# A change to a kernel

A Trainium2 kernel in raw Bass. Each change is traced through the code before it is run; then its result is given, and at the end why.

## The inputs

The reference program's inputs, by name, type and shape:

~~~text
x: float32 [16, 128, 256]
ctx_1024: float32 [16, 128, 256]
mask_1x1xSxS2_ik0: int32 [1, 1, 128, 128]
mask_BxS2_bk0: bool [16, 128]
L0_xattn_wq_w: float32 [256, 256]
L0_xattn_wq_b: float32 [256]
L0_xattn_wk_w: float32 [256, 256]
L0_xattn_wk_b: float32 [256]
L0_xattn_wv_w: float32 [256, 256]
L0_xattn_wv_b: float32 [256]
L0_xattn_out_w: float32 [256, 256]
L0_xattn_out_b: float32 [256]
L0_ffn_w_gate: float32 [8, 256]
L0_ffn_w1: float32 [8, 256, 128]
L0_ffn_w2: float32 [8, 128, 256]
L0_ffn_w3: float32 [8, 256, 128]
L0_ffn_sw1: float32 [256, 256]
L0_ffn_sw2: float32 [256, 256]
L0_ffn_sw3: float32 [256, 256]
L0_ffn_expert_bias: float32 [8]
L1_ffn_router_kernel_DE: float32 [256, 8]
L1_ffn_kernel_gating_EDF: float32 [8, 256, 512]
L1_ffn_kernel_up_EDF: float32 [8, 256, 512]
L1_ffn_kernel_down_EFD: float32 [8, 512, 256]
L2_xattn_Wq: float32 [256, 256]
L2_xattn_bq: float32 [256]
L2_xattn_Wk: float32 [256, 256]
L2_xattn_bk: float32 [256]
L2_xattn_Wv: float32 [256, 256]
L2_xattn_bv: float32 [256]
L2_xattn_Wo: float32 [256, 256]
L2_xattn_bo: float32 [256]
L2_ffn_kernel: float32 [256, 256]
L2_ffn_bias: float32 [256]
L2_ffn_a: float32 [256, 16]
L2_ffn_b: float32 [16, 256]
L3_xattn_Wk1: float32 [256, 256]
L3_xattn_Wq1: float32 [256, 256]
L3_xattn_Wv1: float32 [256, 256]
L3_xattn_Wk2: float32 [256, 256]
L3_xattn_Wq2: float32 [256, 256]
L3_xattn_Wv2: float32 [256, 256]
L3_xattn_W1: float32 [256, 256]
L3_xattn_b1: float32 [256]
L3_xattn_W2: float32 [256, 256]
L3_xattn_b2: float32 [256]
L3_xattn_gamma: float32 [256]
L3_xattn_beta: float32 [256]
L3_ffn_gate_w: float32 [8, 256]
L3_ffn_w1: float32 [8, 1024, 256]
L3_ffn_w2: float32 [8, 256, 1024]
L3_ffn_w3: float32 [8, 1024, 256]
~~~

## The kernel

This version passes the check below. Parts that the changes do not touch are left out, as marked.

~~~python
from contextlib import ExitStack
import concourse.bass as bass
from concourse import mybir
P = 128
TILES = 16
T = 4
GROUPS = TILES // T
STREAMS = 2
TS = T // STREAMS
FIRST = TILES - T
D = 256
KC = D // P
H = 16
HD = D // H
# ... lines 15 to 21 stand in the diff
HID0 = 128
E0 = 10
PAIR = E0 // 2 - 1
VW = HD + 1
HIDS = {1: 512, 3: 1024}
# ... lines 27 to 33 left out
ALU = mybir.AluOpType
ACT = mybir.ActivationFunctionType
AX = mybir.AxisListType.X
# ... lines 37 to 43 stand in the diff
    def __init__(self):
# ... lines 45 to 51 stand in the diff
                b = ACC[self.acc % len(ACC)]
                self.acc += 1
            else:
                b = RING[self.ring % len(RING)]
                self.ring += 1
            table[key] = (b, self.done[b], per[b])
            per[b] += 1
        plan = {key: (b, base, per[b], k) for key, (b, base, k) in table.items()}
        for b in range(8):
            self.done[b] += turns * per[b]
        return plan
def job(plan, key, turn):
    b, base, per, k = plan[key]
    return b, turn * per + (base + k + 1)
class Waits:
    def __init__(self, engine):
        self.engine = engine
        self.plan = None
    def at_least(self, sem, plan, key, turn, more):
# ... lines 71 to 74 left out
        if self.had.get(b, -1) < base + k + more:
            self.had[b] = base + k + more
            self.engine.wait_ge(sem[b], n + more)
        return b
STEPS = {"phase1": 160, "routed": 1, "layer1": 96, "phase3": 133, "last": 16}
def build(nc, ins, out):
    x_in, ctx_in, mask_qk, mask_bk = ins["x"], ins["ctx"], ins["mask_qk"], ins["mask_bk"]
    bp = BankPlan()
# ... lines 83 to 96 left out
    for i in range(T + 3):
        if i < T:
            ffn_steps.append(("up", i))
        if 2 <= i < T + 2:
            ffn_steps.append(("hT", i - 2))
        if i >= 3:
            ffn_steps.append(("down", i - 3))
    for s, i in ffn_steps:
        k1.append(("acc", "y", i) if s == "down" else (s, i))
    l1_keys = [("xT3", 0), ("xT3", 1), ("lg1",), ("rk",)]
    j1 = bp.phase(k1, 1)
    k1f = []
    for key in k1:
        if key == ("xT1", 0):
            k1f += l1_keys[0:3]
        k1f.append(key)
        if key == ("lg",):
            k1f.append(("rk",))
    jf = bp.phase(k1f, GROUPS - 1)
    jr0 = bp.phase([("cnt",), ("gt",)], 1)
# ... lines 117 to 146 stand in the diff
                  ("xT7",)):
        for u in range(STREAMS):
            k3 += [(n, u) for n in names]
    front3 = [(n, u) for u in range(STREAMS) for n in ("cT", "k2", "v2")]
    j3f = bp.phase(front3, 1)
# ... lines 152 to 160 stand in the diff
            return ctx.enter_context(nc.sbuf_tensor(name, shape, dt))
        sems = {}
        def sem(name):
            if name not in sems:
                sems[name] = ctx.enter_context(nc.semaphore(name))
            return sems[name]
        bank = [ctx.enter_context(nc.psum_tensor(f"bank{b}", [P, 512], F32)) for b in range(8)]
        bank_full = [sem(f"bank_full{b}") for b in range(8)]
        bank_empty = [sem(f"bank_empty{b}") for b in range(8)]
        xs_dram = nc.dram_tensor("expert_rows_in", ((SPARE + 1) * SLOT, D), F32, kind="Internal").ap()
        ys_dram = nc.dram_tensor("expert_rows_out", ((SPARE + 1) * SLOT, D), F32, kind="Internal").ap()
        X = sb("x_stream", [P, TILES * D])
        ident = sb("ident", [P, P])
# ... lines 174 to 198 left out
        BIG = sb("work", [P, 12288])
# ... lines 200 to 215 left out
        xT = sb("norm_cols", [P, KC, T * P])
        AO = sb("att_rows", [P, T, D])
        aT = sb("att_cols", [P, KC, T * P])
        V0 = sb("v_rows", [P, T, H, VW])
        SCORE_BIAS = sb("score_bias", [P, H, P])
        EXTRA = sb("extra", [P, 3072])
# ... lines 222 to 246 left out
        tile_e = sb("tile_expert", [1, MOE_TILES], I32)
# ... lines 248 to 260 left out
        WB = [BIG[:, 6144 * u:6144 * (u + 1)] for u in range(2)]
# ... lines 262 to 264 left out
        S16 = EXTRA[:, 0:1024].rearrange("p (t h k) -> p t h k", t=T, h=H)
        S16b = EXTRA[:, 1024:2048].rearrange("p (t h k) -> p t h k", t=T, h=H)
        O16 = EXTRA[:, 2048:3072].rearrange("p (t n) -> p t n", t=T)
# ... lines 268 to 272 left out
        GT = BIG[:, 3712:4224]
        SGR = BIG[:, 4224:5248].rearrange("p (t k n) -> p t k n", t=T, k=2)
        HR = BIG[:, 5248:6272].rearrange("p (a n) -> p a n", a=2 * T)
# ... lines 276 to 286 stand in the diff
        V4 = BIG[:, 2048:3072].rearrange("p (t n) -> p t n", t=T)
        V3 = BIG[:, 3072:4096].rearrange("p (t n) -> p t n", t=T)
        k4T = BIG[:, 4096:5120].rearrange("p (c n) -> p c n", c=KC)
# ... lines 290 to 296 left out
        YA = [buf[:, 0:2 * T * D].rearrange("p (a n) -> p a n", n=D) for buf in (EXTRA, BIG)]
# ... lines 298 to 303 left out
        def per_tile(ps, n=D):
            return ps[:, 0:TS * n].rearrange("p (t n) -> p t n", t=TS)
        xstream = lambda g, u: X[:, ds((T * g + TS * u) * D, TS * D)]
        KM = EXTRA[:, 2048:2048 + T * P]
        dist_i = AO[:, 2, 0:P].bitcast(I32)
        flat_i = AO[:, 3, 0:2 * TILES].bitcast(I32)
        DIST = AO[:, 0, 0:P]
        NEG = AO[:, 1, 0:P]
        xg = lambda g, t: X[:, ds((T * g + t) * D, D)]
        xgroup = lambda g: X[:, ds(g * T * D, T * D)].rearrange("p (t n) -> p t n", t=T)
# ... lines 314 to 322 left out
                  (row_bias[:, :, :].rearrange("p a n -> p (a n)"), ins["row_bias"].partition_broadcast(P)),
                  (col_bias[:, :, :], ins["col_bias"])]
# ... lines 325 to 331 stand in the diff
            nk = PAIRBLK[k]
            q = NA[:, t, :].rearrange("p (h d) -> p h d", h=H)
# ... lines 334 to 341 left out
        def _(sp):
            def load_x(g, name):
                sp.dma_start(xgroup(g), x_in[ds(g * T, T), :, :].rearrange("t p n -> p t n")).then_inc(sem(name), 16)
# ... lines 345 to 356 left out
            for i in range(zrows.shape[0]):
                sp.dma_start(zrows[i, :, :].rearrange("p (r d) -> p r d", d=D), rep(ZERO[:, :], ZCHUNK)).then_inc(sem("lists_zeroed"), 16)
            def ctx_loads():
                b, n = job(j1, ("cT", 1), 0)
                sp.wait_ge(bank_full[b], n + 1)
                sp.dma_start(CG[:, :, :], ctx_in[T:2 * T, :, :].rearrange("t p n -> p t n")).then_inc(sem("ctx_loaded"), 16)
                with sp.Fori(1, GROUPS - 1) as g:
                    b, n = job(jf, ("cT", 1), g)
                    sp.wait_ge(bank_full[b], n)
                    sp.dma_start(CG[:, :, :], ctx_in[ds((g + 1) * T, T), :, :].rearrange("t p n -> p t n")).then_inc(sem("ctx_loaded"), 16)
                    sp.wait_ge(sem("normed_l1"), 2 * g)
                    sp.dma_start(CG2[:, :, :], ctx_in[ds(g * T, T), :, :].rearrange("t p n -> p t n")).then_inc(sem("ctx2_loaded"), 16)
                    sp.wait_ge(sem("rows_sent"), 16 * 2 * T * g)
                    sp.sem_inc(sem("norm_rows_free"), 1)
# ... lines 371 to 374 left out
                sp.sem_inc(sem("norm_rows_free"), 1)
                for i in range(yrows.shape[0]):
                    sp.dma_start(yrows[i, :, :].rearrange("p (r d) -> p r d", d=D), rep(ZERO[:, :], ZCHUNK)).then_inc(sem("results_zeroed"), 16)
# ... lines 378 to 425 stand in the diff
            experts(1)
            b, n = job(j3f, ("cT", 1), 0)
            sp.wait_ge(bank_full[b], n + 1)
            sp.dma_start(CG[:, :, :], ctx_in[T:2 * T, :, :].rearrange("t p n -> p t n")).then_inc(sem("ctx_loaded"), 16)
            with sp.Fori(0, GROUPS - 2) as i:
                b, n = job(j3, ("cT", 1), i)
                sp.wait_ge(bank_full[b], n + 1)
                sp.dma_start(CG[:, :, :], ctx_in[ds((i + 2) * T, T), :, :].rearrange("t p n -> p t n")).then_inc(sem("ctx_loaded"), 16)
                sp.wait_ge(sem("rows_sent"), 16 * 2 * T * (i + (GROUPS + 1)))
                sp.sem_inc(sem("norm_rows_free"), 1)
            sp.wait_ge(sem("rows_sent"), 16 * 2 * T * (2 * GROUPS - 1))
            sp.sem_inc(sem("norm_rows_free"), 1)
            sp.wait_ge(sem("tiles_planned"), 2)
            experts(3)
            with sp.Fori(0, GROUPS) as g:
                sp.wait_ge(sem("x_final"), PRIMED + g + 1)
                sp.dma_start(out[ds(g * T, T), :, :].rearrange("t p n -> p t n"), xgroup(g)).then_inc(sem("out_stored"), 16)
            sp.wait_ge(sem("out_stored"), 16 * GROUPS)
        @block.tensor
        def _(pe):
            empties = Waits(pe)
            def fill(plan, g, key):
                b = empties.at_least(bank_empty, plan, key, g, 0)
                return bank[b], b
            def ready(plan, g, key):
                empties.at_least(bank_empty, plan, key, g, 1)
            def mm(o, l, r, a=True, z=True):
                return pe.matmul(o, l, r, start=a, stop=z)
            def turn_rows(plan, g, name, rows):
                for c in range(KC):
# ... lines 456 to 458 left out
                    m.then_inc(bank_full[b], 1)
            def cols(plan, g, name, w, src):
                for m in range(KC):
# ... lines 462 to 464 left out
                    last.then_inc(bank_full[b], 1)
            def rows2(plan, g, name, w, src):
                for a in range(2):
# ... lines 468 to 472 left out
                    last.then_inc(bank_full[b], 1)
            def rows1(plan, g, name, w, src):
                for t in range(T):
# ... lines 476 to 478 left out
                    last.then_inc(bank_full[b], 1)
            def logits(plan, g, name, w, src=xT):
# ... lines 481 to 484 left out
                last.then_inc(bank_full[b], 1)
            def list_ranks(plan, g, turn):
# ... lines 487 to 493 left out
                last.then_inc(bank_full[b], 1)
# ... lines 495 to 500 left out
            def phase1(plan, turn, g, prev):
# ... lines 502 to 514 left out
                for a, i in att_order:
                    t, m, u, w = i // 2, i % 2, i % KB, i % SB
                    if a == "s":
                        pe.wait_ge(sem("k_heads"), UNITS * g + (i + 1))
                        for j in range(2):
                            ps, b = fill(plan, turn, ("s", i, j))
                            mm(ps[:, :].rearrange("p (h k) -> p h k", h=4), qT[:, m, t * P:(t + 1) * P],
                               Kb[:, u, 4 * j:4 * j + 4, :]).then_inc(bank_full[b], 1)
                    elif a == "p":
                        pe.wait_ge(sem("probs"), UNITS * g + (i + 1))
                        for j in range(2):
# ... lines 526 to 528 left out
                            last.then_inc(bank_full[b], 1)
                    else:
# ... lines 531 to 537 left out
                        if m == 1:
                            last.then_inc(bank_full[b_o], 1)
# ... lines 540 to 555 left out
                for s, i in ffn_steps:
                    t, p = i, PAIR
                    if s == "up":
# ... lines 559 to 561 left out
                        last.then_inc(bank_full[b], 1)
                    elif s == "hT":
# ... lines 564 to 567 left out
                        last.then_inc(bank_full[b], 1)
                    else:
# ... lines 570 to 574 left out
                        last.then_inc(bank_full[b], 1)
            def routed_start():
                pe.wait_ge(sem("choices_counted"), 1)
                ps, b = fill(jr0, 0, ("cnt",))
                mm(ps[:, 0:E], ones[:, :], SEL[:, 0, :]).then_inc(bank_full[b], 1)
# ... lines 580 to 585 left out
                last.then_inc(bank_full[b], 1)
                ready(jr0, 0, ("gt",))
            def routed(g):
                pe.wait_ge(sem("pairs_built"), g + 1)
                ps, b = fill(jr, g, ("ow",))
                for t in range(T):
                    last = pe.transpose(ps[:, t * P:(t + 1) * P], OWS[:, t, :], ident[:, :])
                last.then_inc(bank_full[b], 1)
                ready(jr, g, ("ow",))
                for t in range(T):
                    ps, b = fill(jr, g, ("gu", t))
                    mm(ps[:, :], OWT[:, t, :], GT).then_inc(bank_full[b], 1)
                ps, b = fill(jr, g, ("hs",))
                for t in range(T):
                    ready(jr, g, ("gu", t))
                    for k in range(2):
                        last = mm(ps[:, 0:64], HR[:, 2 * t + k, :], OHS[:, 2 * t + k, :], t == 0 and k == 0, t == T - 1 and k == 1)
                last.then_inc(bank_full[b], 1)
            def routed_end():
                ready(jr, GROUPS - 1, ("hs",))
                ps, b = fill(jr1, 0, ("dn",))
# ... lines 607 to 648 stand in the diff
                    for c in range(KC):
                        for t in range(TS):
                            last = pe.transpose(ps[:, (c * TS + t) * P:(c * TS + t + 1) * P], rows[:, u * TS + t, c * P:(c + 1) * P], ident[:, :])
                    last.then_inc(bank_full[b], 1)
                    ready(plan, turn, (name, u))
                def project(name, u, w, src):
                    ps, b = fill(plan, turn, (name, u))
                    for m in range(KC):
                        for c in range(KC):
                            last = mm(ps[:, m * TS * P:(m + 1) * TS * P], w[:, c, m * P:(m + 1) * P], cols_of(src, u)[:, c, :], c == 0, c == KC - 1)
                    last.then_inc(bank_full[b], 1)
                def project_rows(name, u, w, src):
                    ps, b = fill(plan, turn, (name, u))
                    for t in range(TS):
                        for c in range(KC):
                            last = mm(ps[:, t * D:(t + 1) * D], cols_of(src, u)[:, c, t * P:(t + 1) * P], w[:, c, :], c == 0, c == KC - 1)
                    last.then_inc(bank_full[b], 1)
                def scores(name, u, q, k):
# ... lines 667 to 670 left out
                    last.then_inc(bank_full[b], 1)
                def attend(i, u, pname, oname, v):
# ... lines 673 to 676 left out
                    last.then_inc(bank_full[b], 1)
# ... lines 678 to 681 left out
                    last.then_inc(bank_full[b], 1)
# ... lines 683 to 755 left out
                if following is not None:
# ... lines 757 to 759 left out
            for m in range(KC):
                ps, b = fill(pre, 0, ("wab", m))
                mm(ps[:, 0:D], LORA_A[:, m * P:(m + 1) * P], LORA_B[:, :]).then_inc(bank_full[b], 1)
            pe.wait_ge(sem("w0_loaded"), 16 * len(W0))
            phase1(j1, 0, 0, None)
            with pe.Fori(0, GROUPS - 1) as n:
                phase1(jf, n, n + 1, n)
            routed_start()
            with pe.Fori(0, GROUPS) as g:
                routed(g)
            routed_end()
# ... lines 771 to 779 stand in the diff
            with pe.Fori(0, GROUPS - 1) as g:
                phase3(j3, g, g, g + 1)
            phase3(j3e, 0, GROUPS - 1, None)
            all_experts(3)
        @block.scalar
        def _(act):
            fulls = Waits(act)
            def full(plan, g, key):
                b = fulls.at_least(bank_full, plan, key, g, 1)
                return bank[b], b
            def copy_cols(plan, g, name, dst, bias=None):
                for m in range(KC):
                    ps, b = full(plan, g, (name, m))
                    if bias is None:
                        act.activation(dst[:, m, :], ps[:, :], ACT.Copy).then_inc(bank_empty[b], 1)
                    else:
                        act.activation(dst[:, m, :], ps[:, :], ACT.Identity, bias=col_bias[:, bias, m:m + 1]).then_inc(bank_empty[b], 1)
            def phase1(plan, turn, g, prev):
# ... lines 798 to 803 left out
                for n in range(UNITS + 2):
# ... lines 805 to 810 left out
                    if n >= 2:
                        i = n - 2
                        for j in range(2):
                            ps, b = full(plan, turn, ("p", i, j))
                            act.activation(PT[:, i % KB, 4 * j:4 * j + 4, :], ps[:, :].rearrange("p (h k) -> p h k", h=4), ACT.Copy).then_inc(bank_empty[b], 1)
# ... lines 816 to 824 left out
                for i in range(T + 2):
                    if i < T:
                        t, p = i, PAIR
                        ps, b = full(plan, turn, ("up", i))
# ... lines 829 to 831 left out
                    if i >= 2:
                        ps, b = full(plan, turn, ("hT", i - 2))
                        act.activation(HT0[:, (i - 2) % 3, :], ps[:, 0:256], ACT.Copy).then_inc(bank_empty[b], 1)
            def routed(g):
                ps, b = full(jr, g, ("ow",))
                act.activation(OWT, ps[:, :].rearrange("p (t n) -> p t n", t=T), ACT.Copy).then_inc(bank_empty[b], 1)
# ... lines 838 to 840 left out
            def exps16(g):
                act.wait_ge(sem("shifted16"), g + 1)
                act.activation(EXTRA[:, 1024:2048], EXTRA[:, 1024:2048], ACT.Exp).then_inc(sem("probs16"), 1)
            def router_exps(turn):
                act.wait_ge(sem("router_in"), 2 * turn + 1)
# ... lines 846 to 862 stand in the diff
                    act.activation(dst, per_chunk(ps), ACT.Copy).then_inc(bank_empty[b], 1)
                def biased(name, u, dst, bias):
# ... lines 865 to 871 left out
                def turned_probs(name):
                    for u in streams:
                        ps, b = full(plan, turn, (name, u))
                        act.activation(tiles(PT2, u), per_tile(ps, P), ACT.Copy).then_inc(bank_empty[b], 1)
# ... lines 876 to 898 left out
                for u in streams:
                    ps, b = full(plan, turn, ("v3", u))
                    act.activation(tiles(V3, u), per_tile(ps), ACT.Copy).then_inc(bank_empty[b], 1)
# ... lines 902 to 909 left out
                for u in streams:
                    copy("nT", u, cols_of(xT, u))
                if following is not None:
                    front()
                for u in streams:
                    copy("xT7", u, cols_of(xT, u))
# ... lines 916 to 918 left out
            with act.Fori(0, GROUPS - 1) as n:
                phase1(jf, n, n + 1, n)
            with act.Fori(0, GROUPS) as g:
                routed(g)
            exps16(GROUPS - 1)
# ... lines 924 to 932 stand in the diff
                phase3(j3, g, g, g + 1)
            phase3(j3e, 0, GROUPS - 1, None)
            all_experts(3)
        @block.vector
        def _(dve):
# ... lines 938 to 945 left out
            def alone():
                dve.sem_inc(sem("dve_passed"), 1)
            def enter(turn, per):
                turn_of[0], step[1], step[2] = turn, per, 0
            def leave(turns):
# ... lines 951 to 954 left out
            def full(plan, g, key):
                b = fulls.at_least(bank_full, plan, key, g, 1)
                return bank[b], b
            def evacuated(plan, g, key):
                empties.at_least(bank_empty, plan, key, g, 1)
            def tt(o, a, b, op):
                return dve.tensor_tensor(o, a, b, op)
# ... lines 962 to 1001 left out
            def phase1(plan, turn, g, prev):
# ... lines 1003 to 1030 left out
                def norm_out(t):
# ... lines 1032 to 1036 left out
                    tt(AO[:, t, :].rearrange("p (h d) -> p h d", h=H), o[:, :, 0:HD], bc(r, HD), ALU.mult).then_inc(bank_empty[b], 1)
# ... lines 1038 to 1094 left out
                for i in range(T):
                    ps, b = full(plan, turn, ("up", i))
                    dve.wait_ge(sem("silu_rows"), T * g + (i + 1))
                    pair = ps[:, :].rearrange("p (a n) -> p a n", a=2)
# ... lines 1099 to 1106 left out
            def routed_start():
# ... lines 1108 to 1121 left out
                count, begin, end = small[:, 1, 0:E], small[:, 2, 0:E], small[:, 3, 0:E]
                before = cmpa[:, 0:E * E].rearrange("p (i j) -> p i j", i=E)
# ... lines 1124 to 1138 left out
            def routed(g):
# ... lines 1140 to 1143 left out
                tt(OWS.rearrange("p t (k n) -> p (t k) n", k=2), OHS, bc(WV[:, ds(g * 2 * T, 2 * T)], E * E), ALU.mult).then_inc(sem("pairs_built"), 1)
# ... lines 1145 to 1157 left out
            def layer1_scores(g, between=None):
                dve.wait_ge(sem("norm_rows_free"), g + PRIMED)
# ... lines 1160 to 1180 left out
            def both(g, product, total, first, between):
                for i in range(2):
# ... lines 1183 to 1190 left out
                    dve.wait_ge(sem("products"), 4 * g + (first + i + 1))
# ... lines 1192 to 1264 left out
            def plan_tiles():
# ... lines 1266 to 1298 left out
                d(dve.tensor_copy(tile_e[0:1, :], wide[0:1, 3, 0:J]))
                settle()
# ... lines 1301 to 1329 stand in the diff
                settle()
                for t in range(T):
                    d(dve.scalar_tensor_tensor(xg(g, t), YA[u][:, 2 * t, :], CWP[:, 2 * t:2 * t + 1], xg(g, t), ALU.mult, ALU.add))
                settle()
            def phase3(plan, turn, g, following, front_only=False):
# ... lines 1335 to 1393 left out
                dve.wait_ge(sem("norm_rows_free"), g + (PRIMED + GROUPS))
# ... lines 1395 to 1534 left out
            with dve.Fori(0, GROUPS // 2) as i:
                enter(i, STEPS["last"])
                for u in range(2):
                    g = 2 * i + u
                    dve.wait_ge(sem("x_final"), g + PRIMED)
# ... lines 1540 to 1545 left out
                    last.then_inc(sem("x_final"), 1)
            leave(GROUPS // 2)
        @block.gpsimd
        def _(pool):
            def alone():
                pool.sem_inc(sem("pool_passed"), 1)
# ... lines 1552 to 1577 left out
            def gather(g, turn, u=0):
                pool.tensor_copy(IDXP[:, u, :], IDX[:, ds(g * 2 * T, 2 * T)]).then_inc(sem("gather_index"), 1)
# ... lines 1580 to 1585 left out
            def phase1(plan, turn, g, prev):
# ... lines 1587 to 1592 left out
                def spread(i):
# ... lines 1594 to 1597 left out
                    if i >= KB:
                        b, n = job(plan, ("s", i - KB, 1), turn)
                        pool.wait_ge(bank_full[b], n + 1)
# ... lines 1601 to 1639 left out
            def phase3(plan, turn, g, following, front_only=False):
# ... lines 1641 to 1665 left out
                if following is not None:
# ... lines 1667 to 1674 left out
                pool.wait_ge(c, cn[0])
            for b in range(8):
                pool.sem_inc(bank_full[b], 1)
# ... lines 1678 to 1683 stand in the diff
            k(pool.memset(ones[:, :], 1.0))
            k(pool.memset(neg_half[:, :], -0.5))
            k(pool.memset(lower8[:, :, :], 1.0))
# ... lines 1687 to 1695 left out
            k(pool.iota(jrow_i[0:1, :], [[1, MOE_TILES], [0, E]], base=0, channel_multiplier=0))
# ... lines 1697 to 1700 left out
            sel = lambda o, pat, b, cm, fill, op=ALU.is_ge: k(pool.affine_select(out=o, in_=o, pattern=pat, compare_op=op, fill=fill, base=b, channel_multiplier=cm))
# ... lines 1702 to 1712 left out
            pool.affine_select(out=head_of[:, :], in_=head_of[:, :], pattern=[[HD, 8]], compare_op=ALU.is_ge, fill=0.0,
# ... lines 1714 to 1718 left out
            with pool.Fori(0, GROUPS - 1) as n:
                phase1(jf, n, n + 1, n)
            layer1(GROUPS - 1)
# ... lines 1722 to 1735 stand in the diff
                    gather(2 * i + u, 2 * i + (GROUPS + u), u)
_OUT_SHAPE = (TILES, P, D)
def kernel(**inputs):
# ... lines 1739 to 1741 left out
    A = {k: np.asarray(v) for k, v in inputs.items()}
# ... lines 1743 to 1759 left out
    F = "L0_ffn_"
    gate = np.concatenate([A[F + "w1"], A[F + "sw1"].T.reshape(D, 2, HID0).transpose(1, 0, 2)])
    up = np.concatenate([A[F + "w3"], A[F + "sw3"].T.reshape(D, 2, HID0).transpose(1, 0, 2)])
    down = np.concatenate([A[F + "w2"], A[F + "sw2"].T.reshape(2, HID0, D)])
# ... lines 1764 to 1766 left out
    def experts(gate, up, down):
        hid = gate.shape[2]
        gu = np.concatenate([gate, up], axis=2).reshape(E, KC, P, 2 * hid).transpose(0, 2, 1, 3).reshape(E, P, -1)
        dn = down.reshape(E, hid // P, P, D).transpose(0, 2, 1, 3).reshape(E, P, -1)
        return np.concatenate([gu, dn], axis=2)
# ... lines 1772 to 1781 left out
~~~

## The check

Each version is built for the chip and then run in the instruction-level simulator with its race detector on. The run must end, and the outputs must be finite and agree with the reference within bounds. A version can fail by a data race, a semaphore race, a deadlock, NaN or inf, wrong values, a read of memory that it has not written, or a refusal by the build. The simulator fills memory that was never written with NaN and refuses most reads of bytes that still belong to an earlier tile.

## Change 1, to the kernel above

~~~diff
--- before.py
+++ after.py
@@ -15,7 +15,7 @@
 E = 8
 NTOK = TILES * P
 CAP = NTOK
-SLOT = 256
+SLOT = 128
 REGION = CAP // SLOT
 MOE_TILES = 2 * NTOK // SLOT + E - 1
 SPARE = E * REGION
@@ -37,7 +37,7 @@
 RMAX = bass.bass_isa.ReduceOp.max
 ds = bass.ds
 PRIMED = 2
-PRIMED_SEMS = ["norm_rows_free", "result_free0", "result_free1", "x_final"]
+PRIMED_SEMS = ["norm_rows_free", "x_final"]
 RING = [0, 1, 2, 3, 4, 5]
 ACC = [6, 7]
 class BankPlan:
@@ -45,7 +45,9 @@
         self.done = [0] * 8
         self.ring = 0
         self.acc = 0
-    def phase(self, keys, turns):
+    def phase(self, keys, turns, ring=None):
+        if ring is not None:
+            self.ring, self.acc = ring, 0
         per, table = [0] * 8, {}
         for key in keys:
             if key[0] == "acc":
@@ -117,30 +119,41 @@
     jr = bp.phase([("ow",)] + [("gu", t) for t in range(T)] + [("hs",)], GROUPS)
     jr1 = bp.phase([("dn",)], 1)
     j2 = bp.phase(l1_keys, 1)
-    def moe_steps(hc, second):
-        seq = [(u, c) for u in range(2 if second else 1) for c in range(hc)]
-        steps = [("xsT", 0)]
-        for i in range(len(seq) + 2):
-            if i < len(seq):
-                steps.append(("up",) + seq[i])
-                if seq[i][0] == 0 and seq[i][1] == hc - 3 and second:
+    def moe_steps(h, kind):
+        ups = [(0, c) for c in range(h)] + [(1, c) for c in range(h)]
+        downs = [(1, c) for c in range(h)] + [(0, c) for c in range(h)]
+        steps = []
+        for n in range(2 * h):
+            if kind != "end":
+                if n == h - 1:
                     steps.append(("xsT", 1))
-            if i >= 2:
-                steps.append(("down",) + seq[i - 2])
+                if n == 2 * h - 1:
+                    steps.append(("xsT", 0))
+            if kind != "end" or ups[n][0] == 0:
+                steps.append(("up",) + ups[n])
+            if kind != "start" or downs[n][0] == 0:
+                steps.append(("down",) + downs[n])
         return steps
     def moe_keys(steps):
         keys = []
         for s in steps:
             if s[0] == "down":
                 if s[2] == 0:
-                    keys += [("acc", "y", s[1], 0), ("acc", "y", s[1], 1)]
+                    keys.append(("acc", "y", s[1]))
             else:
                 keys.append(s)
         return keys
+    LOOPS = MOE_TILES // 2
+    def moe_plan(hid):
+        h = hid // P // 2
+        kinds = (("start", 1), ("loop", LOOPS - 1), ("end", 1))
+        plans = {"first": ([], bp.phase([("xsT", 0)], 1))}
+        for kind, turns in kinds:
+            steps = moe_steps(h, kind)
+            plans[kind] = (steps, bp.phase(moe_keys(steps), turns, 0))
+        return plans
     moe = {}
-    LOOPS = MOE_TILES // 2
-    moe[1] = [(moe_steps(4, True), bp.phase(moe_keys(moe_steps(4, True)), LOOPS)),
-              (moe_steps(4, False), bp.phase(moe_keys(moe_steps(4, False)), 1))]
+    moe[1] = moe_plan(HIDS[1])
     k3 = []
     for names in (("xT4", "q2"), ("s2",), ("k4", "v4"), ("p2", "o2"), ("oT2", "x2"), ("xT5", "f2"),
                   ("xT6", "q3", "k3"), ("s3",), ("v3",), ("p3", "o3"), ("aT", "q4"), ("s4",), ("p4", "o4"), ("nT", "h"), ("ff",),
@@ -152,9 +165,7 @@
     at = k3.index(("xT7", 0))
     j3 = bp.phase(k3[:at] + front3 + k3[at:] + [("lg1",), ("rk",)], GROUPS - 1)
     j3e = bp.phase(k3 + [("lg1",), ("rk",)], 1)
-    moe[3] = [(moe_steps(8, True), bp.phase(moe_keys(moe_steps(8, True)), LOOPS)),
-              (moe_steps(8, False), bp.phase(moe_keys(moe_steps(8, False)), 1))]
-    tiles_before = {1: (0, 0), 3: (LOOPS + 1, LOOPS)}
+    moe[3] = moe_plan(HIDS[3])
     ctx = ExitStack()
     with ctx:
         def sb(name, shape, dt=F32):
@@ -276,11 +287,11 @@
         HS = BIG[:, 6272:6336]
         EO = BIG[:, 6336:6592]
         wide = SCORE_BIAS[0:1, :, :].rearrange("p h k -> p (h k)")[:, 0:6 * MOE_TILES * E].rearrange("p (a n) -> p a n", a=6)
-        XS = aT[:, :, :].rearrange("p c (h n) -> p c h n", h=2)
-        xsT = xT[:, :, :].rearrange("p c (u n) -> p u c n", u=2)
+        XS = aT[:, 0, :].rearrange("p (u n) -> p u n", u=2)
+        xsT = xT[:, :, :].rearrange("p c (u n) -> p u c n", u=4)
         SG = SCORE_BIAS[:, 0:12, :].rearrange("p (b a) k -> p b (a k)", b=len(RING))
-        HT = EXTRA[:, 0:2048].rearrange("p (c n) -> p c n", c=8)
-        YS = AO[:, :, :].rearrange("p (u h) n -> p u h n", u=2)
+        HT = EXTRA[:, 0:2048].rearrange("p (u c n) -> p u c n", u=2, c=8)
+        YS = AO[:, 0:2, :]
         SC2 = BIG[:, 0:512].rearrange("p (t k) -> p t k", t=T)
         PT2 = BIG[:, 512:1024].rearrange("p (t k) -> p t k", t=T)
         V2 = BIG[:, 1024:2048].rearrange("p (t n) -> p t n", t=T)
@@ -325,7 +336,7 @@
         w1loads = [(W0["q"], ins["w0q"]), (W0["k"], ins["w0k"]), (W0["v"], ins["w0v"]), (W0["o"], ins["w0o"]),
                    (W13, ins["w13"]), (W2, ins["w2"])]
         w3loads = [(W3[n], ins["w3" + n]) for n in L3N] + [(KER, ins["kernel"])]
-        ZCHUNK = 10
+        ZCHUNK = 43
         zrows = xs_dram.rearrange("(a p r) d -> a p (r d)", p=P, r=ZCHUNK)
         yrows = ys_dram.rearrange("(a p r) d -> a p (r d)", p=P, r=ZCHUNK)
         def score_products(tt, dst, t, k):
@@ -378,48 +389,64 @@
             def experts(layer):
                 wsrc = ins[f"moe{layer}"]
                 width = wsrc.shape[2]
-                def load_weights(u, j):
+                h = HIDS[layer] // P // 2
+                split = KC * 4 * h * P
+                def load_up(u, j):
                     e = sp.value_load(tile_e[0:1, ds(j, 1)], min_val=0, max_val=E - 1)
-                    sp.dma_start(WB[u][:, 0:width], wsrc[ds(e, 1), :, :].rearrange("a p n -> p (a n)")).then_inc(sem(f"w_loaded{u}"), 16)
+                    sp.dma_start(WB[u][:, 0:split], wsrc[ds(e, 1), :, 0:split].rearrange("a p n -> p (a n)")).then_inc(sem(f"up_loaded{u}"), 16)
+                def load_down(u, j):
+                    e = sp.value_load(tile_e[0:1, ds(j, 1)], min_val=0, max_val=E - 1)
+                    sp.dma_start(WB[u][:, split:width], wsrc[ds(e, 1), :, split:width].rearrange("a p n -> p (a n)")).then_inc(sem(f"down_loaded{u}"), 16)
                 def load_rows(u, j):
                     r = sp.value_load(tile_r[0:1, ds(j, 1)], min_val=0, max_val=SPARE)
-                    sp.dma_start(XS[:, u, :, :], xs_dram[ds(r * SLOT, SLOT), :].rearrange("(h p) d -> p h d", p=P)).then_inc(sem(f"rows_loaded{u}"), 16)
-                def load(u, j):
-                    load_rows(u, j)
-                    load_weights(u, j)
-                def buffers_free(plan, turn, u):
-                    b, n = job(plan, ("acc", "y", u, 1), turn)
+                    sp.dma_start(XS[:, u, :], xs_dram[ds(r * SLOT, SLOT), :]).then_inc(sem(f"rows_loaded{u}"), 16)
+                def filled(plan, turn, key):
+                    b, n = job(plan, key, turn)
                     sp.wait_ge(bank_full[b], n + 1)
-                def store(plan, turn, pair, u, j):
-                    for h in range(2):
-                        b, n = job(plan, ("acc", "y", u, h), turn)
-                        sp.wait_ge(bank_empty[b], n + 1)
+                def store(plan, turn, u, j):
+                    b, n = job(plan, ("acc", "y", u), turn)
+                    sp.wait_ge(bank_empty[b], n + 1)
                     r = sp.value_load(tile_r[0:1, ds(j, 1)], min_val=0, max_val=SPARE)
-                    sp.dma_start(ys_dram[ds(r * SLOT, SLOT), :].rearrange("(h p) d -> p h d", p=P), YS[:, u, :, :]).then_inc(sem(f"y_stored{u}"), 16)
-                    sp.wait_ge(sem(f"y_stored{u}"), (pair + tiles_before[layer][u] + 1) * 16)
-                    sp.sem_inc(sem(f"result_free{u}"), 1)
-                loop, tail = moe[layer][0][1], moe[layer][1][1]
-                load_weights(0, 0)
+                    sp.dma_start(ys_dram[ds(r * SLOT, SLOT), :], YS[:, u, :]).then_inc(sem(f"y_stored{u}"), 16)
+                first, start, loop, end = (moe[layer][kind][1] for kind in ("first", "start", "loop", "end"))
+                def pair(plan, turn, i, before, more):
+                    filled(plan, turn, ("xsT", 1))
+                    if more:
+                        load_rows(1, 2 * i + 3)
+                    filled(plan, turn, ("up", 0, h - 1))
+                    load_up(0, 2 * i + 2)
+                    if before:
+                        filled(plan, turn, ("acc", "y", 1))
+                        load_down(1, 2 * i + 1)
+                        store(plan, turn, 1, 2 * i - 1)
+                    if more:
+                        filled(plan, turn, ("xsT", 0))
+                        load_rows(0, 2 * i + 4)
+                        filled(plan, turn, ("up", 1, h - 1))
+                        load_up(1, 2 * i + 3)
+                    filled(plan, turn, ("acc", "y", 0))
+                    load_down(0, 2 * i + 2)
+                    store(plan, turn, 0, 2 * i)
+                load_up(0, 0)
+                load_down(0, 0)
                 sp.wait_ge(sem("rows_sent"), 16 * 2 * TILES * (1 if layer == 1 else 2))
                 load_rows(0, 0)
                 load_rows(1, 1)
-                load_weights(1, 1)
+                load_up(1, 1)
+                load_down(1, 1)
+                filled(first, 0, ("xsT", 0))
+                load_rows(0, 2)
                 if layer == 1:
                     sp.sem_inc(sem("norm_rows_free"), 1)
                     for dst, src in w3loads:
                         sp.dma_start(dst, src).then_inc(sem("w3_loaded"), 16)
                     sp.dma_start(CG[:, :, :], ctx_in[0:T, :, :].rearrange("t p n -> p t n")).then_inc(sem("ctx_loaded"), 16)
-                with sp.Fori(0, LOOPS - 1) as i:
-                    for u in range(2):
-                        buffers_free(loop, i, u)
-                        load(u, 2 * i + (2 + u))
-                        store(loop, i, i, u, 2 * i + u)
-                i = LOOPS - 1
-                buffers_free(loop, i, 0)
-                load(0, 2 * LOOPS)
-                for u in range(2):
-                    store(loop, i, i, u, 2 * i + u)
-                store(tail, 0, LOOPS, 0, 2 * LOOPS)
+                pair(start, 0, 0, False, True)
+                with sp.Fori(0, LOOPS - 2) as n:
+                    pair(loop, n, n + 1, True, True)
+                pair(loop, LOOPS - 2, LOOPS - 1, True, False)
+                store(end, 0, 1, 2 * LOOPS - 1)
+                store(end, 0, 0, 2 * LOOPS)
             ctx_loads()
             sp.wait_ge(sem("tiles_planned"), 1)
             sp.wait_ge(sem("results_zeroed"), 16 * yrows.shape[0])
@@ -607,42 +634,55 @@
                 for e in range(E):
                     last = mm(ps[0:E, 0:D], HS[:, E * e:E * e + E], W2[:, e, :], e == 0, e == E - 1)
                 last.then_inc(bank_full[b], 1)
-            def experts(layer, turn, pair, steps, plan):
+            def experts(layer, i, kind, turn, before, before_turn):
+                steps, plan = moe[layer][kind]
                 hc = HIDS[layer] // P
-                before = [pair + n for n in tiles_before[layer]]
-                ybank = {}
+                earlier = [0, 0] if layer == 1 else [LOOPS + 1, LOOPS]
                 up = {u: WB[u][:, 0:KC * 2 * hc * P].rearrange("p (c n) -> p c n", c=KC) for u in range(2)}
                 dn = {u: WB[u][:, KC * 2 * hc * P:KC * 2 * hc * P + hc * D].rearrange("p (c n) -> p c n", c=hc) for u in range(2)}
+                def emptied_before(key):
+                    b, n = job(before, key, before_turn)
+                    pe.wait_ge(bank_empty[b], n + 1)
+                ybank = {}
                 for s in steps:
                     u = s[1]
                     if s[0] == "xsT":
-                        pe.wait_ge(sem(f"rows_loaded{u}"), 16 * (before[u] + 1))
-                        ps, b = fill(plan, turn, s)
-                        for c in range(KC):
-                            for h in range(2):
-                                last = pe.transpose(ps[:, (2 * c + h) * P:(2 * c + h + 1) * P], XS[:, u, h, c * P:(c + 1) * P], ident[:, :])
-                        last.then_inc(bank_full[b], 1)
+                        pe.wait_ge(sem(f"rows_loaded{u}"), 16 * (i + (earlier[u] + (2 if u == 0 else 1))))
+                        turned_rows(plan, turn, u)
                     elif s[0] == "up":
-                        c = s[2]
-                        if c == 0:
-                            pe.wait_ge(sem(f"w_loaded{u}"), 16 * (before[u] + 1))
-                            ready(plan, turn, ("xsT", u))
+                        if s[2] == 0:
+                            pe.wait_ge(sem(f"up_loaded{u}"), 16 * (i + (earlier[u] + 1)))
+                            if u == 0:
+                                emptied_before(("xsT", 0))
+                            else:
+                                ready(plan, turn, ("xsT", 1))
                         ps, b = fill(plan, turn, s)
                         for a in range(2):
-                            for k in range(KC):
-                                last = mm(ps[:, a * 256:(a + 1) * 256], up[u][:, k, (a * hc + c) * P:(a * hc + c + 1) * P],
-                                          xsT[:, u, k, :], k == 0, k == KC - 1)
+                            for j in range(2):
+                                c = 2 * s[2] + j
+                                for k in range(KC):
+                                    last = mm(ps[:, (2 * a + j) * P:(2 * a + j + 1) * P], up[u][:, k, (a * hc + c) * P:(a * hc + c + 1) * P],
+                                              xsT[:, u, k, :], k == 0, k == KC - 1)
                         last.then_inc(bank_full[b], 1)
                     else:
-                        c = s[2]
-                        if c == 0:
-                            ybank[u] = [fill(plan, turn, ("acc", "y", u, h)) for h in range(2)]
-                        ready(plan, turn, ("up", u, c))
-                        for h in range(2):
-                            ps, b = ybank[u][h]
-                            last = mm(ps[:, 0:D], HT[:, c, h * P:(h + 1) * P], dn[u][:, c, :], c == 0, c == hc - 1)
-                            if c == hc - 1:
-                                last.then_inc(bank_full[b], 1)
+                        if s[2] == 0:
+                            pe.wait_ge(sem(f"down_loaded{u}"), 16 * (i + (earlier[u] + (1 if u == 0 else 0))))
+                            ybank[u] = fill(plan, turn, ("acc", "y", u))
+                        if u == 0:
+                            ready(plan, turn, ("up", 0, s[2]))
+                        else:
+                            emptied_before(("up", 1, s[2]))
+                        ps, b = ybank[u]
+                        for j in range(2):
+                            c = 2 * s[2] + j
+                            last = mm(ps[:, 0:D], HT[:, u, c, :], dn[u][:, c, :], c == 0, c == hc - 1)
+                        if c == hc - 1:
+                            last.then_inc(bank_full[b], 1)
+            def turned_rows(plan, turn, u):
+                ps, b = fill(plan, turn, ("xsT", u))
+                for c in range(KC):
+                    last = pe.transpose(ps[:, c * P:(c + 1) * P], XS[:, u, c * P:(c + 1) * P], ident[:, :])
+                last.then_inc(bank_full[b], 1)
             def phase3(plan, turn, g, following, front_only=False):
                 def turned(name, u, rows):
                     ps, b = fill(plan, turn, (name, u))
@@ -771,9 +811,13 @@
             layer1_logits(j2, 0, GROUPS - 1)
             list_ranks(j2, 0, GROUPS - 1)
             def all_experts(layer):
-                with pe.Fori(0, LOOPS) as i:
-                    experts(layer, i, i, *moe[layer][0])
-                experts(layer, 0, LOOPS, *moe[layer][1])
+                first, start, loop = (moe[layer][kind][1] for kind in ("first", "start", "loop"))
+                pe.wait_ge(sem("rows_loaded0"), 16 * (1 if layer == 1 else LOOPS + 2))
+                turned_rows(first, 0, 0)
+                experts(layer, 0, "start", 0, first, 0)
+                with pe.Fori(0, LOOPS - 1) as n:
+                    experts(layer, n + 1, "loop", n, loop, n - 1)
+                experts(layer, LOOPS, "end", 0, loop, LOOPS - 2)
             all_experts(1)
             pe.wait_ge(sem("w3_loaded"), 16 * len(w3loads))
             phase3(j3f, 0, 0, None, True)
@@ -846,17 +890,19 @@
                 act.activation(small[:, 1, :], small[:, 1, :], ACT.Exp).then_inc(sem("router_exp"), 1)
                 act.wait_ge(sem("router_in"), 2 * turn + 2)
                 act.activation(small[:, 8, 0:T], small[:, 8, 0:T], ACT.Exp).then_inc(sem("router_exp"), 1)
-            def experts(layer, turn, pair, steps, plan):
-                hc = HIDS[layer] // P
+            def experts(layer, i, kind, turn):
+                steps, plan = moe[layer][kind]
+                h = HIDS[layer] // P // 2
                 for s in steps:
                     if s[0] == "up":
                         ps, b = full(plan, turn, s)
                         act.activation(SG[:, b, :], ps[:, 0:256], ACT.Silu).then_inc(sem("silu_slots"), 1)
-                    elif s[0] == "down" and s[2] == hc - 1:
+                    elif s[0] == "down" and s[2] == h - 1:
                         u = s[1]
-                        ps, b = full(plan, turn, ("acc", "y", u, 0))
-                        act.wait_ge(sem(f"result_free{u}"), pair + (PRIMED + tiles_before[layer][u]))
-                        act.activation(YS[:, u, 0, :], ps[:, 0:D], ACT.Copy).then_inc(bank_empty[b], 1)
+                        ps, b = full(plan, turn, ("acc", "y", u))
+                        stored = i - u + (0 if layer == 1 else LOOPS + 1 - u)
+                        act.wait_ge(sem(f"y_stored{u}"), 16 * (stored + PRIMED))
+                        act.activation(YS[:, u, :], ps[:, 0:D], ACT.Copy).then_inc(bank_empty[b], 1)
             def phase3(plan, turn, g, following, front_only=False):
                 def copy(name, u, dst):
                     ps, b = full(plan, turn, (name, u))
@@ -924,9 +970,10 @@
             copy_cols(j2, 0, "xT3", kT)
             router_exps(GROUPS - 1)
             def all_experts(layer):
-                with act.Fori(0, LOOPS) as i:
-                    experts(layer, i, i, *moe[layer][0])
-                experts(layer, 0, LOOPS, *moe[layer][1])
+                experts(layer, 0, "start", 0)
+                with act.Fori(0, LOOPS - 1) as n:
+                    experts(layer, n + 1, "loop", n)
+                experts(layer, LOOPS, "end", 0)
             all_experts(1)
             phase3(j3f, 0, 0, None, True)
             with act.Fori(0, GROUPS - 1) as g:
@@ -1301,29 +1348,30 @@
                 dve.tensor_copy(tile_r[0:1, :], wide[0:1, 5, 0:J]).then_inc(sem("tiles_planned"), 1)
                 d(dve.memset(base[:, :], 0.0))
                 settle()
-            def experts(layer, turn, pair, steps, plan):
-                hc = HIDS[layer] // P
-                first = 0 if layer == 1 else MOE_TILES * (HIDS[1] // P)
+            def experts(layer, i, kind, turn):
+                steps, plan = moe[layer][kind]
+                h = HIDS[layer] // P // 2
+                first = 0 if layer == 1 else MOE_TILES * (HIDS[1] // P // 2)
                 n = 0
                 for s in steps:
                     if s[0] == "xsT":
-                        ps, b = full(plan, turn, s)
-                        dve.tensor_copy(xsT[:, s[1], :, :], ps[:, :].rearrange("p (c n) -> p c n", c=KC)).then_inc(bank_empty[b], 1)
+                        rows_out(plan, turn, s[1])
                     elif s[0] == "up":
                         _, u, c = s
                         n += 1
                         ps, b = full(plan, turn, s)
-                        dve.wait_ge(sem("silu_slots"), pair * (2 * hc) + (first + n))
-                        tt(HT[:, c, :], ps[:, 256:512], SG[:, b, :], ALU.mult).then_inc(bank_empty[b], 1)
-                    elif s[2] == hc - 1:
-                        u = s[1]
-                        ps, b = full(plan, turn, ("acc", "y", u, 1))
-                        dve.wait_ge(sem(f"result_free{u}"), pair + (PRIMED + tiles_before[layer][u]))
-                        dve.tensor_copy(YS[:, u, 1, :], ps[:, 0:D]).then_inc(bank_empty[b], 1)
+                        dve.wait_ge(sem("silu_slots"), i * (2 * h) + (first + n))
+                        tt(HT[:, u, 2 * c:2 * c + 2, :], ps[:, 256:512].rearrange("p (c n) -> p c n", c=2),
+                           SG[:, b, :].rearrange("p (c n) -> p c n", c=2), ALU.mult).then_inc(bank_empty[b], 1)
+            def rows_out(plan, turn, u):
+                ps, b = full(plan, turn, ("xsT", u))
+                dve.tensor_copy(xsT[:, u, :, :], ps[:, 0:D].rearrange("p (c n) -> p c n", c=KC)).then_inc(bank_empty[b], 1)
             def all_experts(layer):
-                with dve.Fori(0, LOOPS) as i:
-                    experts(layer, i, i, *moe[layer][0])
-                experts(layer, 0, LOOPS, *moe[layer][1])
+                rows_out(moe[layer]["first"][1], 0, 0)
+                experts(layer, 0, "start", 0)
+                with dve.Fori(0, LOOPS - 1) as n:
+                    experts(layer, n + 1, "loop", n)
+                experts(layer, LOOPS, "end", 0)
             def combine(g, turn, u=0):
                 d(dve.tensor_copy(CWP[:, :], CW[:, ds(g * 2 * T, 2 * T)]))
                 dve.wait_ge(sem(f"rows_gathered{u}"), 16 * 2 * T * (turn + 1))
@@ -1678,6 +1726,8 @@
                 pool.sem_inc(bank_empty[b], 1)
             for n in PRIMED_SEMS:
                 pool.sem_inc(sem(n), PRIMED)
+            for u in range(2):
+                pool.sem_inc(sem(f"y_stored{u}"), 16 * PRIMED)
             pool.memset(ZERO[:, :], 0.0).then_inc(sem("zero_set"), 1)
             k(pool.memset(ident[:, :], 0.0))
             k(pool.memset(tri[:, :], 1.0))
@@ -1722,14 +1772,14 @@
             pool.wait_ge(sem("absmax"), 1)
             pool.partition_all_reduce(MX[:, 2:3], MX[:, 1:2], P, RMAX).then_inc(sem("absmax_all"), 1)
             for u in range(2):
-                pool.wait_ge(sem(f"y_stored{u}"), 16 * (LOOPS + 1 - u))
+                pool.wait_ge(sem(f"y_stored{u}"), 16 * (PRIMED + LOOPS + 1 - u))
             gather(0, 0)
             phase3(j3f, 0, 0, None, True)
             with pool.Fori(0, GROUPS - 1) as g:
                 phase3(j3, g, g, g + 1)
             phase3(j3e, 0, GROUPS - 1, None)
             for u in range(2):
-                pool.wait_ge(sem(f"y_stored{u}"), 32 * (LOOPS + 1 - u))
+                pool.wait_ge(sem(f"y_stored{u}"), 16 * (PRIMED + 2 * (LOOPS + 1 - u)))
             with pool.Fori(0, GROUPS // 2) as i:
                 for u in range(2):
                     pool.wait_ge(sem("x_final"), 2 * i + (PRIMED + u - 1))
~~~

### Trace

1. Hunks in order.
 - `SLOT` 256→128: REGION 16, MOE_TILES 39, SPARE 128.
 - `PRIMED_SEMS` loses `result_free0/1`.
 - `phase` may reset `ring` and `acc`.
 - `moe_steps`, `moe_keys` and `moe_plan` build plans first/start/loop/end, with LOOPS = 19.
 - `XS`, `xsT`, `HT` and `YS` are reshaped inside `aT`, `xT`, `EXTRA` and `AO`.
 - `ZCHUNK` becomes 43.
 - SP `experts`: weights split into `up_loaded`/`down_loaded`, new `pair`, and `store` loses its wait on `y_stored`.
 - PE, ACT and DVE `experts` are rewritten around `turned_rows`, `emptied_before` and `rows_out`.
 - Pool primes `y_stored{u}` by 32 and its waits shift by PRIMED.

2. Shapes. `xs_dram` has 129·128 = 16512 rows. Over 128 partitions that is 129 rows, or three chunks of 43, so the zeroing covers all of it. `wide` takes 6·39·8 = 1872 of the 2048 columns of `SCORE_BIAS`. `XS` is 2×256 of 512, `HT` is 2·8·128 = 2048 of 3072, and `YS` is two rows of `AO`. Layer 3 weights: split 4096 plus 2048 make 6144, exactly one `WB`. Layer 1: 2048 + 1024. All fit. The bodies of `plan_tiles` and of the row scatter are left out, so their use of SLOT cannot be read.

3. Bank plan, h = 2. The start steps are up00; xsT1, up01; up10, down00; xsT0, up11, down01. Ring banks: up00→0, xsT1→1, up01→2, up10→3, xsT0→4, up11→5, with y0→6. Loop uses the same ring banks, with y1→6 and y0→7. End: up00→0, up01→1, y1→6, y0→7.
 For h = 4: up00..up02→0,1,2, xsT1→3, up03→4, up10→5, up11→0, up12→1, xsT0→2, up13→3.

4. Is `experts(layer, n + 1, "loop", n, loop, n - 1)` right at n = 0, where the earlier turn is −1? `job` gives `turn * per + (base + k + 1)`. For h = 2, xsT0 on bank 4 has per 1 and k 0, giving base; the wait is base+1, which with one primed count means all earlier jobs on bank 4 are emptied, the last being start's xsT0. For h = 4, xsT0 on bank 2 has per 2 and k 1: −2+base+2 = base again. up10 (per 1), up11, up12 and up13 (per 2, k 1) give the same. End uses turn 17, the last of 18. The ring reset makes this exact.

5. Load counts. Rows for u=0 go 0, 2, then 2i+4 in pair i. PE waits `16 * (i + 2)` for xsT0 of pair i, which is tile 2i+2: pair 0 needs the second load, pair 18 the twentieth, tile 38, loaded in pair 17. Rows for u=1 need i+1: tile 37 is the nineteenth, also loaded in pair 17. `up_loaded0` in end is the twentieth, issued in pair 18. `down_loaded1` needs i: pair 1 the first, end the nineteenth, issued in pair 18 as tile 37. Layer 3 adds [20, 19], equal to the tiles of each side. Every load after a layer's opening ones follows a `filled` that proves the previous load of that semaphore was consumed, so no two of these share it in flight.

6. Overwrites. `load_up(0, ...)` follows up(0,h-1) on `bank_full`, `load_down(u, ...)` follows y of u, and `load_rows` follows the transpose. `HT[:, u]` is rewritten after an up that PE issues behind the earlier downs; the Trainium skill's TensorE page states that matmuls complete in program order, so the up's count covers the downs. `xsT[u]` is rewritten after a transpose issued behind all its ups. `SG[b]` is reused only after the bank was refilled, hence after DVE emptied it.

7. PSUM. Each up bank holds four groups in columns 0, 128, 256 and 384, each finished before the next starts. The PSUM page warns that a start clears the bits of the whole bank, but no group is open at that moment. ACT reads columns 0:256 and DVE waits `silu_slots` before reading 256:512, so there is no collision. The silu count for layer 3 starts at 39·2 = 78, which is what layer 1 produces; within a layer pair i adds 2h. The DVE operands match as [P,2,128].

8. Does anything block? SP in pair 0 waits xsT1, up01, xsT0, up11, y0 in PE order, and each needs only loads already issued. In a middle pair the y1 store waits ACT's evacuation, which waits `16 * (stored + PRIMED)` with stored = i−1, from a store issued one pair earlier. In end, i = 19 asks for 18 stores of side 1 and 19 of side 0, all issued. Layer 3 adds 19 and 20. No cycle appears. SP has more `value_load` calls than before; whether registers suffice cannot be read here.

9. The removed wait. Before, `store` ended with `sp.wait_ge(sem(f"y_stored{u}"), ...)`, so SP held back until each result had landed, and every store was ordered before the next one whichever side it was on. Now `store` issues the DMA and goes on. What does `y_stored` still order? ACT waits it per side: `act.wait_ge(sem(f"y_stored{u}"), ...)` before writing `YS[:, u, :]`. That orders side 0 stores among themselves and side 1 stores among themselves. It protects `YS`.

10. Does it also order a side 1 store against the next side 0 store in DRAM? In end, `store(end, 0, 1, 37)` waits y1's `bank_empty`, and `store(end, 0, 0, 38)` waits y0's. ACT's evacuation of y0 waited `y_stored0` for 19 earlier side 0 stores; nothing waited on the 37 store. So the two DMAs may be in flight together. The DMA page says two DMAs through one engine or queue are not ordered, and completion is not FIFO per issuing engine. The pair 36 then 37 is alike: y1's evacuation waits only `y_stored1`.

11. Can they write the same rows? The destination is `ys_dram[ds(r * SLOT, SLOT), :]`, with r from `tile_r` bounded by `max_val=SPARE`. The DRAM tensors carry one slot past the E·REGION expert slots, and `MOE_TILES = 2*NTOK/SLOT + E - 1` is the worst case, 39. Real counts use the sum of ceil(count/128): 32 if all divide evenly, about 36 for ordinary counts. Tiles beyond that need some destination, and the single `SPARE` slot appears to be it, though the line that computes `wide[0:1, 5, 0:J]`, which is copied into `tile_r`, is left out. With 37 or fewer used tiles, tiles 37 and 38 both write rows 16384..16511 with no order; with 36, tile 36 joins them. The values may well be equal, but the accesses are still unordered writes.

12. Other removals. `result_free` is gone from both sides, so no orphan wait remains. Pool's `16 * (PRIMED + LOOPS + 1 - u)` counts 20 and 19 stores plus the priming, so the gathers see every result. The priming precedes every store through ACT's first wait of 32.

13. Weighing. Plans, counts, shapes and buffer reuse hold. The one open place is the pair of consecutive stores to the spare slot, formerly serialized by SP's wait on `y_stored`. It would be met at the tail of the layer 1 experts, before any output. It depends on at least two adjacent unused tiles sharing SPARE, likely with 39 tiles planned. The forecast is a data race in DRAM on `expert_rows_out`, with some doubt because `plan_tiles` is unseen.

Verdict before the run: it fails with a data race (chance of passing: 27 in 100).

### Result

The version failed with a data race.

~~~text
RaceCondition: Single-core race (core 0)
WRITE(expert_rows_out) without proper synchronization with prior op WRITE(expert_rows_out) that updates y_stored0 to 336, but this WRITE only waited on y_stored0 >= 320. Both are SDMA packets (numbered per (queue, engine) ring, over the whole run, in the order their producers registered them): prior is packets on HWDGE queue of SP (qSPDynamicHW) engines 0,1,2,3,4,5,6,7,8,9,10,11,12,13,14,15 (#201 on engine 0); current is packets on HWDGE queue of SP (qSPDynamicHW) engines 0,1,2,3,4,5,6,7,8,9,10,11,12,13,14,15 (#202 on engine 0): same ring (engine 0), but no packet from #201 up to (not includin [cut]
Prior Instruction I-619 :  SP DMACopy out=[dt.float32@expert_rows_out_set:R[SP_tmp_617][[256, 128], [1, 256]], R64[SP_bcreg1_lo:SP_bcreg1_hi]] in=[dt.float32@att_rows_set:[[1024, 128], [1, 256]], R64[SP_bcreg1_lo:SP_bcreg1_hi]] queue=qSPDynamicHW mode=Copy oob_is_err=True cce_op=AluOpType.bypass single_packet=False ant_dge_precooked=True  update:S[y_stored0]+=16
Current Instruction I-636 :  SP DMACopy out=[dt.float32@expert_rows_out_set:R[SP_tmp_634][[256, 128], [1, 256]], R64[SP_bcreg1_lo:SP_bcreg1_hi]] in=[dt.float32@att_rows_set+256:[[1024, 128], [1, 256]], R64[SP_bcreg1_lo:SP_bcreg1_hi]] queue=qSPDynamicHW mode=Copy oob_is_err=True cce_op=AluOpType.bypass single_packet=False ant_dge_precooked=True  update:S[y_stored1]+=16
~~~

## Trying a fix

Steps 10 and 11 found it. The cut message's 336 is 16 * (PRIMED + 19), tile 36's store; tile 37's, updating `y_stored1`, has only 320 behind it. `store` must wait for the other side's `i` earlier stores, before every issue, in both layers.

~~~diff
--- before.py
+++ after.py
@@ -404,7 +404,8 @@
                     b, n = job(plan, key, turn)
                     sp.wait_ge(bank_full[b], n + 1)
-                def store(plan, turn, u, j):
+                def store(plan, turn, i, u, j):
                     b, n = job(plan, ("acc", "y", u), turn)
                     sp.wait_ge(bank_empty[b], n + 1)
+                    sp.wait_ge(sem(f"y_stored{1 - u}"), 16 * (i + (PRIMED + (0 if layer == 1 else LOOPS + u))))
                     r = sp.value_load(tile_r[0:1, ds(j, 1)], min_val=0, max_val=SPARE)
                     sp.dma_start(ys_dram[ds(r * SLOT, SLOT), :], YS[:, u, :]).then_inc(sem(f"y_stored{u}"), 16)
@@ -419,5 +420,5 @@
                         filled(plan, turn, ("acc", "y", 1))
                         load_down(1, 2 * i + 1)
-                        store(plan, turn, 1, 2 * i - 1)
+                        store(plan, turn, i, 1, 2 * i - 1)
                     if more:
                         filled(plan, turn, ("xsT", 0))
@@ -427,5 +428,5 @@
                     filled(plan, turn, ("acc", "y", 0))
                     load_down(0, 2 * i + 2)
-                    store(plan, turn, 0, 2 * i)
+                    store(plan, turn, i, 0, 2 * i)
                 load_up(0, 0)
                 load_down(0, 0)
@@ -446,6 +447,6 @@
                     pair(loop, n, n + 1, True, True)
                 pair(loop, LOOPS - 2, LOOPS - 1, True, False)
-                store(end, 0, 1, 2 * LOOPS - 1)
-                store(end, 0, 0, 2 * LOOPS)
+                store(end, 0, LOOPS, 1, 2 * LOOPS - 1)
+                store(end, 0, LOOPS, 0, 2 * LOOPS)
             ctx_loads()
             sp.wait_ge(sem("tiles_planned"), 1)
~~~

Tile 2i follows i side 1 stores, and tile 2i-1 follows i side 0 stores, so one count serves both. Tile 37 now waits for 336. Layer 3 adds 19 on side 1 and 20 on side 0, which is LOOPS + u. ACT's wait still orders each side within itself. Only stores already issued are awaited, so no deadlock arises. The remaining risk is a second fault in the layer 3 part, which the first run never reached. Chance of passing: 85 in 100.

The patched version passed the check.

The run confirms that the program is free of the reported race in both layers and that the added wait brings no deadlock; the patched version was not run on a chip. The patch cures the fault with a real order. It gives up the overlap of stores from the two sides, also where their slots differ, so "before every issue" asks more than the shared rows need. That those rows are shared rests on the left-out `plan_tiles`. The check reported no other fault.

## Why change 1 failed

The deciding rule is from the Trainium skill's DMA page: a completion semaphore orders two DMAs, and one issuing queue does not, since a later write may land before an earlier one even within a ring. Before the change, SP's own wait on `y_stored` after each store protected these lines. A chip could mix the two writes; whether anything reads the spare rows is not printed, so harm is unclear.

The trace in hindsight. The forecast was right, for the right cause. Steps 9 to 11 decided it: the lost wait in `store`, ordering per side only, and a spare slot that is likely shared. Step 10 set out tiles 37 and 38 first and added "The pair 36 then 37 is alike"; it was this second pair that the run reported.

Step 11 rested on left-out lines of `plan_tiles` and on the guess "about 36 for ordinary counts". The result supports it: an earlier pair, such as 35 and 36, is just as unordered but was not reported, so likely 36 tiles were in use.

The doubt about `value_load` registers in step 8 is settled for the build, since the program ran. The patched version also bears out the plans and counts of both layers within this check.

To carry over. When a change drops a wait on a DMA's completion, check that any two stores that can reach the same DRAM rows, padding or spare slots included, are still ordered by some wait on the earlier one's completion, since one issuing queue does not order them.
